# A change to a kernel

A Trainium2 kernel in raw Bass. Each change is traced through the code before it is run; then its result is given, and at the end why.

## The inputs

From the reference program:

~~~python
kernel_name = 'mk_seq_postln_d1_jaxref_r8_d602ba'
_drawn_inputs = setup_inputs
def setup_inputs(seed: int=0):
    np.random.seed(seed)
    _w = jnp.asarray
    def _L0_attn_setup():
        import jax, jax.numpy as jnp
        import numpy as np
        DIM = 128
        N_HEADS = 16
        B, T = (2, 256)
        key = jax.random.key(seed)
        ks = jax.random.split(key, 9)
        s = 1.0 / np.sqrt(DIM)
        return {'x': jax.random.normal(ks[0], (B, T, DIM), dtype=jnp.float32), 'Wq': jax.random.normal(ks[1], (DIM, DIM), dtype=jnp.float32) * s, 'bq': jnp.zeros((DIM,), dtype=jnp.float32), 'Wk': jax.random.normal(ks[2], (DIM, DIM), dtype=jnp.float32) * s, 'bk': jnp.zeros((DIM,), dtype=jnp.float32), 'Wv': jax.random.normal(ks[3], (DIM, DIM), dtype=jnp.float32) * s, 'bv': jnp.zeros((DIM,), dtype=jnp.float32), 'Wo': jax.random.normal(ks[4], (DIM, DIM), dtype=jnp.float32) * s, 'bo': jnp.zeros((DIM,), dtype=jnp.float32)}
    _L0_attn_in = _L0_attn_setup()
    def _L0_ffn_setup():
        import jax, jax.numpy as jnp
        import numpy as np
        B, S, D, E, F = (2, 128, 128, 14, 256)
        key = jax.random.key(seed)
        k0, k1, k2, k3 = jax.random.split(key, 4)
        h = jax.random.normal(k0, (B, S, D), jnp.float32)
        gate_w = jax.random.normal(k1, (E, D), jnp.float32) * 0.02
        w1 = jax.random.normal(k2, (E, D, F), jnp.float32) * (1.0 / np.sqrt(D).astype(np.float32))
        b1 = jnp.zeros((E, F), jnp.float32)
        w2 = jax.random.normal(k3, (E, F, D), jnp.float32) * (1.0 / np.sqrt(F).astype(np.float32))
        b2 = jnp.zeros((E, D), jnp.float32)
        return {'h': h, 'gate_w': gate_w, 'w1': w1, 'b1': b1, 'w2': w2, 'b2': b2}
    _L0_ffn_in = _L0_ffn_setup()
    _d = {'L0_attn_x': _L0_attn_in['x'], 'L0_attn_Wq': _L0_attn_in['Wq'], 'L0_attn_bq': _L0_attn_in['bq'], 'L0_attn_Wk': _L0_attn_in['Wk'], 'L0_attn_bk': _L0_attn_in['bk'], 'L0_attn_Wv': _L0_attn_in['Wv'], 'L0_attn_bv': _L0_attn_in['bv'], 'L0_attn_Wo': _L0_attn_in['Wo'], 'L0_attn_bo': _L0_attn_in['bo'], 'L0_ffn_gate_w': _L0_ffn_in['gate_w'], 'L0_ffn_w1': _L0_ffn_in['w1'], 'L0_ffn_b1': _L0_ffn_in['b1'], 'L0_ffn_w2': _L0_ffn_in['w2'], 'L0_ffn_b2': _L0_ffn_in['b2']}
    _x0 = _d['L0_attn_x']
    _d['L0_attn_x'] = jax.random.normal(jax.random.fold_in(jax.random.key(seed), 1), (8, 512, 128), dtype=_x0.dtype)
    del _x0
    return _d
def setup_inputs(seed=0):
    import zlib
    import numpy as np
    out = dict(_drawn_inputs(seed))
    spreads = {'L0_attn_bq': (0.0, 0.63),
     'L0_attn_bk': (0.0, 0.8),
     'L0_attn_bv': (0.0, 0.1),
     'L0_attn_bo': (0.0, 0.1),
     'L0_ffn_b1': (0.0, 0.348),
     'L0_ffn_b2': (0.0, 0.1)}
    factors = {}
    for name, (base, spread) in spreads.items():
        noise = np.random.default_rng([zlib.crc32(name.encode()), seed]).standard_normal(out[name].shape)
        drawn = base * np.exp(spread * noise) if base else spread * noise
        out[name] = jnp.asarray(drawn.astype(out[name].dtype))
    for name, factor in factors.items():
        out[name] = (out[name] * factor).astype(out[name].dtype)
    return out
~~~

## The kernel

This version passes the check below. Parts that the changes do not touch are left out, as marked.

~~~python
from contextlib import ExitStack
import concourse.bass as bass
from concourse import mybir
ALU = mybir.AluOpType
ACT = mybir.ActivationFunctionType
AX = mybir.AxisListType
F32 = mybir.dt.float32
F32R = mybir.dt.float32r
BF16 = mybir.dt.bfloat16
I32 = mybir.dt.int32
def post_ln_attention_moe(nc, x, xT, WqT, bq, WkT, bk, WvT, bv, WoT, bo, gateT, w1, b1T, w2, b2, out):
    B, T, D = x.shape
    P = 128
    H = 16
    HD = D // H
    NQ = T // P
    NG = H // 4
    E, _, F = w1.shape
# ... lines 19 to 28 left out
    WR = 4
    B1_AT, W2_AT, B2_AT, WCOLS = F, F + FC, 2 * F + FC, 2 * F + FC + D
    FIN = 4
    FIN_LAG = 2
# ... lines 33 to 38 left out
    EB = NQ * E
    with ExitStack() as ctx:
        def sb(name, shape, dt=F32):
            return ctx.enter_context(nc.sbuf_tensor(name, shape, dt))
        def sem(name):
            return ctx.enter_context(nc.semaphore(name))
        dq = nc.dram_tensor("dq", [H, HD, 8, T], BF16).ap()
        dk = nc.dram_tensor("dk", [H, HD, 8, T], BF16).ap()
        xs_dram = nc.dram_tensor("xs_dram", [DUMP + P, ROW], F32).ap()
# ... lines 48 to 53 stand in the diff
        wq_sb, wk_sb, wv_sb, wo_sb = (sb(n, [P, P]) for n in ("wq_sb", "wk_sb", "wv_sb", "wo_sb"))
        gate_sb = sb("gate_sb", [P, E])
        bq_sb, bk_sb, bv_sb = (sb(n, [P, 1]) for n in ("bq_sb", "bk_sb", "bv_sb"))
        bo_bc = sb("bo_bc", [P, D])
        experts = sb("experts", [P, E, WCOLS])
        b1_sb = sb("b1_sb", [P, E, FC])
# ... lines 60 to 72 stand in the diff
        rz = sb("rz", [P, NQ * 4])
        o_sb = sb("o_sb", [P, T])
# ... lines 75 to 83 left out
        x1s = [[sb(f"x1_{parity}_{choice}", [P, NQ, ROW]) for choice in ("first", "second")]
               for parity in ("even", "odd")]
# ... lines 86 to 88 left out
        lg = sb("lg", [P, NQ, E])
# ... lines 90 to 122 left out
        psum = ctx.enter_context(nc.psum_tensor("psum", [P, 8, T], F32))
        ps_s = psum[:, 0:4, :].rearrange("p (s k) t -> p s k t", s=2)
        ps_t = psum[:, 4:6, :]
        ps_o = psum[:, 6, :]
        ps_m = psum[:, 7, :]
        S = {n: sem(n) for n in """
# ... lines 129 to 136 stand in the diff
            gate_exp tab_link tables_ready padded gate_link
            xsT_filled xsT_copied w_copied h_filled gelu_done y_filled y_copied
            diag_ready summed clipped residual_added fin_stats fin_aggr fin_vpe fin_rstd fin_ready
            """.split()}
        ITEMS = ("m", "ot", "q", "k", "v", "on", "wo", "x1t", "lg", "rk")
        filled = {n: sem(n + "_filled") for n in ITEMS}
        drained = {n: sem(n + "_drained") for n in ITEMS}
        xs_loaded = [sem(f"xs_loaded_{r}") for r in range(STEP)]
        y_scattered = [sem(f"y_scattered_{r}") for r in range(STEP)]
        o_loaded = [sem(f"o_loaded_{u}") for u in range(FIN)]
# ... lines 147 to 168 stand in the diff
            return not isinstance(b, int) or 0 <= b < B
        def ahead(b, c, n):
            return b + (c + n) // NG, (c + n) % NG
        def owner(b, c, item):
# ... lines 173 to 185 stand in the diff
                item = MISC[ORDER[n]]
                ob, _, count = owner(bb, ORDER[n][0], item)
                if live(ob):
                    return item, count + 1
# ... lines 190 to 200 left out
        def pipeline(eng, step, count, unroll, lag, lookup=None):
# ... lines 202 to 227 left out
        def tile_live(j, count=NT):
# ... lines 229 to 242 left out
        def _(sp):
            def hold(s, n):
                sp.wait_ge(s, n)
                if not isinstance(n, int):
                    sp.sem_inc(S["sp_turn"], 1)
            sp.dma_start(xT_sb[:], xT[0]).then_inc(S["xT_loaded"], 16)
            for dst, src in ((wq_sb, WqT), (wk_sb, WkT), (bq_sb, bq), (bk_sb, bk)):
                sp.dma_start(dst[:], src).then_inc(S["const_loaded"], 16)
            sp.wait_ge(S["scratch_src"], 2)
            for dst, fill in ((dq[:, :, 6:8], 0), (dk[:, 1:HD, 6:8], 0), (dk[:, 0:1, 6:8], 1)):
                dims = dst.shape[1]
                sp.dma_start(dst.rearrange("h d r t -> h d (r t)"),
                             filler[:, fill, :].unsqueeze(1).to_broadcast([H, dims, 2 * T])
                             ).then_inc(S["scratch_set"], 16)
            def load_weights():
                sp.dma_start(xTv_sb[:], xT[0]).then_inc(S["xTv_loaded"], 16)
                for dst, src in ((wv_sb, WvT), (wo_sb, WoT), (bv_sb, bv), (gate_sb, gateT)):
                    sp.dma_start(dst[:], src).then_inc(S["weights_loaded"], 16)
                sp.dma_start(bo_bc[:], bo.to_broadcast([P, D])).then_inc(S["weights_loaded"], 16)
                sp.dma_start(b1_sb[:], b1T).then_inc(S["weights_loaded"], 16)
                sp.dma_start(experts[:, :, B2_AT:WCOLS],
                             b2.to_broadcast([P, E * D]).rearrange("p (e d) -> p e d", e=E)
                             ).then_inc(S["weights_loaded"], 16)
            def load_experts():
                sp.dma_start(experts[:, :, 0:F], w1.rearrange("e d f -> d e f")).then_inc(S["experts_loaded"], 16)
                for ch in range(FC):
                    sp.dma_start(experts[:, :, W2_AT + P * ch:W2_AT + P * ch + D],
                                 w2.rearrange("e (c p) d -> c p e d", c=FC)[ch]).then_inc(S["experts_loaded"], 16)
# ... lines 271 to 336 stand in the diff
                                     ).then_inc(S["xTv_loaded"], 16)
                    if c == 2 and live(b):
                        if not (isinstance(b, int) and b == 0):
                            hold(S["xbo_ready"], b)
                        sp.dma_start(xb[:], x[bass.ds(b, 1)].rearrange("b (i p) d -> p (b i) d", p=P)
                                     ).then_inc(S["x_loaded"], 16)
                    if c == 2 and live(b - 1):
# ... lines 344 to 349 stand in the diff
            sp.wait_ge(S["padded"], 16 * (E + 1))
            sp.wait_ge(S["scattered"], B * NQ * TOPK * 16)
# ... lines 352 to 377 left out
            for u in range(FIN):
                sp.wait_ge(out_stored[u], 16 * (B // FIN))
        @block.gpsimd
        def _(pool):
            pool.memset(ident[:], 0.0).then_inc(S["idents_ready"], 1)
# ... lines 383 to 392 stand in the diff
                               pattern=[[-1, P]], channel_multiplier=1).then_inc(S["masks_ready"], 1)
            pool.affine_select(out=tri[:], in_=tri[:], compare_op=ALU.is_gt, fill=0.0, base=0,
                               pattern=[[1, P]], channel_multiplier=-1).then_inc(S["masks_ready"], 1)
            pool.iota(rev[:], [[0, NQ], [-1, E]], base=E, channel_multiplier=0,
# ... lines 397 to 404 left out
            pool.iota(pad[:, D:ROW].bitcast(I32), [[0, ROW - D]], base=TOPK * NTOK,
                      channel_multiplier=1).then_inc(S["iota_ready"], 1)
# ... lines 407 to 409 left out
            def turn():
                pool.sem_inc(S["pool_turn"], 1)
            def reciprocal_spread(b):
                pool.wait_ge(S["aggr_ready"], NQ * (b + 1))
                turn()
                pool.tensor_scalar(vpe[:], mv[:, :, 1], EPS, None, ALU.add).then_inc(S["vpe_ready"], 1)
                pool.wait_ge(S["vpe_ready"], b + 1)
                turn()
# ... lines 418 to 435 stand in the diff
                            for upto, view in (
# ... lines 437 to 439 left out
                                pool.wait_ge(S["exp_done"], n + 5 * p + upto)
                                turn()
                                pool.affine_select(out=view, in_=view, compare_op=ALU.is_ge, fill=0.0, base=0,
                                                   pattern=[[0, view.shape[1]], [1, P]], channel_multiplier=-1
# ... lines 444 to 447 left out
                    if c == 2 and live(b):
# ... lines 449 to 455 left out
                        pool.tensor_tensor(xbo[:], xb[:], bo_bc[:].unsqueeze(1).to_broadcast([P, NQ, D]),
                                           ALU.add).then_inc(S["xbo_ready"], 1)
                    if c == 2 and live(b - 1):
                        place_ids(b - 1, 1 - odd)
                    if not live(b):
                        for p in range(2):
# ... lines 462 to 489 stand in the diff
                    turn()
                if not (isinstance(b, int) and b == 0):
                    pool.wait_ge(S["slot_ready"], b)
                    turn()
# ... lines 494 to 544 left out
        def _(act):
            def exp_bank(b, c, k):
                n = (b * NG + c) * NBANK + k
                act.wait_ge(S["st_filled"], n + 1)
                if k == 0 and not (isinstance(b, int) and b * NG + c < 2):
                    act.wait_ge(S["pv_filled"], b * NG + c - 1)
# ... lines 551 to 567 stand in the diff
                            ob, oc = ahead(b, c, -1)
                            if live(ob):
                                n = ob * NG + oc
                                act.wait_ge(S["pv_filled"], n + 1)
                                if not (isinstance(n, int) and n == 0):
                                    act.wait_ge(filled["ot"], n)
                                act.activation(oT_sb[:], ps_o, ACT.Copy).then_inc(S["oT_copied"], 1)
                        if (c, k) == (2, 7) and live(b - 1):
# ... lines 576 to 595 stand in the diff
                                act.wait_ge(S["const_ready"], 4)
                            act.activation(vst[:].rearrange("p i h w -> p (i h) w")[:, :, 0:HD],
                                           ps_m.rearrange("p (n d) -> p n d", d=HD), ACT.Copy).then_inc(drained["v"], 1)
                        if item == "on":
                            act.wait_ge(filled["on"], ob + 1)
                            if isinstance(ob, int) and ob == 0:
                                act.wait_ge(S["weights_loaded"], 16 * 7)
                            act.activation(onT_sb[:], ps_m, ACT.Identity, bias=bv_sb[:, 0:1]).then_inc(drained["on"], 1)
# ... lines 604 to 609 stand in the diff
            act.activation(lgm[:], lgm[:], ACT.Exp).then_inc(S["gate_exp"], 1)
# ... lines 611 to 630 left out
            def fin_step(i, r, _):
                q, u, _ = lagged(i, r, 0, FIN)
                if not (isinstance(q, int) and q < 2):
                    act.wait_ge(S["summed"], q - 1)
                for k in range(TOPK):
                    for n in range(NQ):
                        last = act.activation(diag[:, u % 2, k, n, :], ident[:], ACT.Copy,
                                              scale=gw[:, 4 + k, bass.ds(q * NQ + n, 1)])
                last.then_inc(S["diag_ready"], 1)
            act.wait_ge(S["gate_link"], 8)
            pipeline(act, fin_step, B, FIN, 0)
        @block.tensor
        def _(pe):
# ... lines 644 to 657 stand in the diff
                    elif u < 4:
                        diag_blocks = bank[:, 2 * P:T].rearrange("p (n w) -> p n w", w=P)
                    else:
                        diag_blocks = bank.rearrange("p (n w) -> p n w", w=2 * P)[:, :, P:2 * P]
                    pe.matmul(diag_blocks, bident[:], bmask[:, 0:diag_blocks.shape[1], :],
                              start=False, stop=True, skip_group_check=True).then_inc(S["s_filled"], 1)
# ... lines 664 to 670 stand in the diff
                for g in (2 * pair, 2 * pair + 1):
                    for j in range(NQ):
# ... lines 673 to 680 stand in the diff
                pe.wait_ge(S["masked"], 6 * n + max(PV_MASKS[j] for j in tiles))
                if 0 in tiles:
                    pe.wait_ge(drained["v"], b + 1)
                    if not (isinstance(n, int) and n == 0):
                        pe.wait_ge(drained["ot"], n)
# ... lines 686 to 692 stand in the diff
                    last.then_inc(S["pv_filled"], 1)
            def turn_back(b, c):
                n = b * NG + c
                pe.wait_ge(S["oT_copied"], n + 1)
# ... lines 697 to 717 stand in the diff
                    pe.wait_ge(S["xTv_loaded"], 16 * (ob + 1))
                    for i in range(NQ):
                        last = pe.matmul(ps_m[:, P * i:P * i + P], xTv_sb[:, P * i:P * i + P], wv_sb[:],
                                         start=True, stop=True)
                if item == "on":
                    pe.wait_ge(drained["ot"], NG * (ob + 1))
                    for i in range(NQ):
                        last = pe.transpose(ps_m[:, P * i:P * i + P], o_sb[:, P * i:P * i + P], ident[:])
                if item == "wo":
                    pe.wait_ge(drained["on"], ob + 1)
                    for i in range(NQ):
                        last = pe.matmul(ps_m[:, P * i:P * i + P], onT_sb[:, P * i:P * i + P], wo_sb[:],
# ... lines 730 to 739 left out
                if item == "rk":
                    pe.wait_ge(S["hot_ready"], ob + 1)
                    pe.matmul(ps_m[:, 0:EB], tri[:], hotb[:].rearrange("p i e -> p (i e)"), start=True, stop=False,
                              skip_group_check=True)
                    for i in range(NQ):
                        for o in range(i + 1, NQ):
                            pe.matmul(ps_m[:, E * o:E * o + E], ones[:], hotb[:, i, :], start=False, stop=False,
                                      skip_group_check=True)
                        last = pe.matmul(ps_m[:, EB:EB + E], ones[:], hotb[:, i, :], start=False, stop=(i == NQ - 1),
                                         skip_group_check=True)
                last.then_inc(filled[item], 1)
            def body(b, odd):
                for c in range(NG):
                    sb_, sc_ = ahead(b, c, 2)
                    pb_, pc_ = ahead(b, c, -1)
# ... lines 755 to 773 stand in the diff
            pe.transpose(ps_m[0:2, 0:P], tile_tab[:], ident[:]).then_inc(S["tab_T"], 1)
# ... lines 775 to 822 left out
        def _(dve):
            def linker(s, base):
                n = [0]
                def link(ins):
                    n[0] += 1
                    ins.then_inc(s, 1)
                    dve.wait_ge(s, base + n[0])
                return link
# ... lines 831 to 837 stand in the diff
                ps = ps_s[:, (c + u) % 2]
# ... lines 839 to 841 left out
                elif u < 4:
# ... lines 843 to 845 left out
                for o, i in todo:
                    last = dve.tensor_reduce(o, i, AX.X, ALU.max, negate=True)
                last.then_inc(S["s_reduced"], 1)
            def normalise(b, c):
                n = b * NG + c
                dve.wait_ge(filled["ot"], n + 1)
                if c == 0 and not (isinstance(b, int) and b == 0):
                    dve.wait_ge(filled["on"], b)
# ... lines 854 to 862 stand in the diff
                    dve.bn_stats(st[:, i, :], y[:, i, :]).then_inc(S["stats_ready"], 1)
# ... lines 864 to 868 left out
            def shared(b, c, item):
# ... lines 870 to 885 stand in the diff
                    dve.tensor_tensor(y[:].rearrange("p i d -> p (i d)"), ps_m,
                                      xbo[:].rearrange("p i d -> p (i d)"), ALU.add).then_inc(done, 1)
                if item == "lg":
                    dve.wait_ge(filled["lg"], ob + 1)
                    dve.tensor_copy(lg[:].rearrange("p i e -> p (i e)"), ps_m[:, 0:EB]).then_inc(done, 1)
                if item == "rk":
                    dve.wait_ge(filled["rk"], ob + 1)
                    dve.wait_ge(S["top_link"], NTOP * (ob + 1))
                    dve.tensor_tensor(rank[:], ps_m[:, 0:EB].rearrange("p (i e) -> p i e", i=NQ),
                                      nxt[:].unsqueeze(1).to_broadcast([P, NQ, E]), ALU.add
                                      ).then_inc(S["rank_link"], 1)
                    dve.wait_ge(S["rank_link"], 5 * ob + 1)
                    dve.tensor_tensor(nxt[:], nxt[:], ps_m[:, EB:EB + E], ALU.add).then_inc(done, 1)
# ... lines 899 to 935 left out
            def rank_part(b, part):
                link = S["rank_link"]
                if part == 0:
                    for k, t in ((0, tmp), (1, tm1)):
                        dve.tensor_tensor(t[:], hot[k][:], rank[:], ALU.mult).then_inc(link, 1)
                if part == 1:
                    for k, t in ((0, tmp), (1, tm1)):
                        dve.wait_ge(link, 5 * b + 2 + k)
                        dve.tensor_reduce(posf[:, k, :], t[:], AX.X, ALU.add).then_inc(link, 1)
                if part == 2:
                    dve.wait_ge(link, 5 * (b + 1))
                    if not (isinstance(b, int) and b == 0):
                        dve.wait_ge(S["scattered"], b * NQ * TOPK * 16)
                    dve.tensor_copy(pos[:], posf[:]).then_inc(S["pos_ready"], 1)
# ... lines 950 to 957 left out
            def body(b, odd):
                for c in range(NG):
# ... lines 960 to 966 left out
                    if isinstance(b, int) and b == B - 2 and c == 1:
# ... lines 968 to 970 left out
                    pb_, pc_ = ahead(b, c, -1)
# ... lines 972 to 977 stand in the diff
                            shared(b, c, SHARED_AT[(c, k)])
                        if (c, k) in STATS_AT and live(b - 1):
                            statistics(b - 1, STATS_AT[c, k])
                        if (c, k) == AGGR_AT and live(b - 1):
                            aggregates(b - 1)
                        if (c, k) in LN_AT and live(b - 1):
                            layernorm_rows(b - 1, LN_AT[c, k], 1 - odd)
# ... lines 985 to 997 stand in the diff
            tab = linker(S["tab_link"], 0)
            rows_of, tiles_of, upto, step_to = (tabs[:, n, :] for n in range(4))
            tab(dve.tensor_copy(first_free[:], nxt[0:1, :]))
            tab(dve.tensor_tensor(rows_of, nxt[:], reg0[:], ALU.subtract))
# ... lines 1002 to 1103 left out
~~~

## The check

Each version is built for the chip and then run in the instruction-level simulator with its race detector on. The run must end, and the outputs must be finite and agree with the reference within bounds. A version can fail by a data race, a semaphore race, a deadlock, NaN or inf, wrong values, a read of memory that it has not written, or a refusal by the build. The simulator fills memory that was never written with NaN and refuses most reads of bytes that still belong to an earlier tile. The race detector takes semaphore waits and drains, with what follows from them, as order. Queue order serves between TensorE's matmuls and transposes, except in the row-tile case below; on another engine it does not order a compute instruction's write after an earlier compute instruction's read, whatever the distance. It also counts as data races, when nothing orders them, two engines on one PSUM bank and 32-partition quadrant, reads included; two matmuls from different row tiles of one tiling mode into one bank and quadrant; and two Pool instructions in which different Q7 cores both read or both write the same 16 partitions, the cores being counted from each operand's start partition. A wait on an engine's compute instruction covers its earlier compute instructions. Most reads of SBUF or PSUM bytes last written under another tensor's name are refused, padding included.

## Change 1, to the kernel above

~~~diff
--- before.py
+++ after.py
@@ -48,6 +48,7 @@
         o_dram = nc.dram_tensor("o_dram", [TOPK * NTOK, D], F32).ap()
         ident = sb("ident", [P, P])
         bident = sb("bident", [P, P], BF16)
+        nident = sb("nident", [P, P], BF16)
         bmask = sb("bmask", [P, 2, P], BF16)
         tri = sb("tri", [P, P], BF16)
         ones = sb("ones", [P, P], BF16)
@@ -60,13 +61,11 @@
         xT_sb = sb("xT_sb", [P, T])
         xTv_sb = sb("xTv_sb", [P, T])
         part = {n: sb(n, [P, T], BF16) for n in ("q_1", "q_2", "q_3", "k_1", "k_2", "k_3")}
-        rest = {"q": sb("q_rest", [P, T]), "k": sb("k_rest", [P, T])}
         filler = sb("filler", [H, 2, 2 * T], BF16)
-        qst = sb("qst", [P, NG, 2, 2, T], BF16)
-        kst = sb("kst", [P, NG, 2, T], BF16)
+        qst = sb("qst", [P, NG, 2, T], BF16)
+        kst = sb("kst", [P, NG, 2, 2, T], BF16)
         vst = sb("vst", [P, NQ, H, 32])
         nmax = sb("nmax", [P, NG, 16])
-        nmrow = sb("nmrow", [16, 2, P])
         nmpart = sb("nmpart", [16, 2, 2, P], BF16)
         probs = sb("probs", [P, 2, 2, 5 * T])
         oT_sb = sb("oT_sb", [P, T])
@@ -129,8 +128,8 @@
             pool_turn dve_turn sp_turn const_loaded weights_loaded experts_loaded bias_placed tab_T
             idents_ready masks_ready iota_ready const_ready scratch_src scratch_set
             st_zeroed xT_loaded xTv_loaded x_loaded xbo_ready
-            q_hi_done k_hi_done q_parts k_parts qk_stored
-            m_parts m_rows st_filled exp_done s_filled s_reduced masked
+            q_parts k_parts q_left k_left q_stored k_stored m_hi
+            m_rows st_filled exp_done s_filled s_reduced masked
             pv_filled oT_copied rz_ready
             stats_ready aggr_ready vpe_ready rstd_ready x1_ready x1_ids x1b_ready xr_copied
             top_link hot_ready rank_link pos_ready scattered slot_ready
@@ -147,22 +146,24 @@
         out_stored = [sem(f"out_stored_{u}") for u in range(FIN)]
         qk_loaded = [sem(f"qk_loaded_{c}") for c in range(NG)]
         MISC = {
-            (0, 0): "q", (0, 3): "m", (0, 4): "k", (0, 8): "v",
-            (1, 0): "on", (1, 2): "m", (1, 4): "wo",
+            (0, 1): "m", (0, 2): "q", (0, 8): "v",
+            (1, 1): "m", (1, 2): "on", (1, 4): "wo",
             (2, 1): "m", (2, 3): "x1t", (2, 5): "lg",
-            (3, 1): "m", (3, 6): "rk"}
+            (3, 1): "m", (3, 2): "k", (3, 8): "rk"}
+        PART_STEP = 2
         UNIT_AT = {0: 0, 2: 1, 4: 2, 6: 3, 8: 4}
         UNIT_PARTS = ([(0, 3, 0)], [(1, 3, 0)], [(0, 2, 0), (0, 0, 3 * P)], [(1, 2, 0), (1, 0, 3 * P)],
                       [(0, 1, 0), (1, 1, 2 * P)])
         PV_AT = {1: (0,), 3: (1,), 5: (3, 2)}
         PV_MASKS = {0: 4, 1: 4, 3: 5, 2: 6}
         OT_COPY_AT, OT_AT = 6, 7
-        SHARED_AT = {(0, 2): "q", (0, 6): "k", (1, 5): "wo", (2, 6): "lg", (3, 8): "rk"}
+        SHARED_AT = {(1, 5): "wo", (2, 6): "lg", (3, 9): "rk"}
+        M_LOW_AT = 2
         STATS_AT = {(1, 6): (0, 1), (1, 7): (2, 3)}
         AGGR_AT = (1, 8)
         LN_AT = {(2, 0): (0, 1), (2, 1): (2, 3)}
         TOP_AT = {(2, 7): (0,), (2, 8): (1,), (2, 9): (2,), (3, 0): (3,), (3, 1): (4,), (3, 2): (5,), (3, 3): (6,)}
-        RANK_AT = {(3, 9): (0,), (0, 1): (1,), (0, 3): (2,)}
+        RANK_AT = {(0, 1): (0,), (0, 3): (1,), (0, 5): (2,)}
         NTOP = 13
         SCATTER_AT = {(0, 1): (0, 1), (1, 0): (2,), (1, 1): (3,), (2, 0): (4, 5), (2, 1): (6, 7)}
         def live(b):
@@ -173,13 +174,13 @@
             if item == "m":
                 bb, cc = ahead(b, c, 1)
                 return bb, cc, bb * NG + cc
-            bb = b + {"q": 1, "k": 1, "v": 0}.get(item, -1)
+            bb = b + {"q": 1, "k": 2, "v": 0}.get(item, -1)
             return bb, None, bb
         ORDER = sorted(MISC)
         def before(b, c, k):
             n = ORDER.index((c, k))
             bb = b
-            for _ in range(2 * len(ORDER)):
+            for _ in range(3 * len(ORDER)):
                 n -= 1
                 if n < 0:
                     n, bb = len(ORDER) - 1, bb - 1
@@ -271,66 +272,55 @@
             def load_stacks(b, c):
                 if not (isinstance(b, int) and b == 0):
                     hold(S["st_filled"], (b - 1) * NBANK * NG + (c + 1) * NBANK)
-                hold(S["qk_stored"], (b + 1) * 112)
-                for e in range(2):
-                    sp.dma_start(kst[:, c, e, :],
-                                 dk.rearrange("(h e c) d r t -> c e h (d r) t", h=2, e=2)[c, e]
+                hold(S["k_stored"], (b + 1) * 48)
+                for h in range(2):
+                    sp.dma_start(kst[64 * h:64 * h + 64, c, h, :, :],
+                                 dk.rearrange("(c e h) d r t -> c h (d r) e t", h=2, e=2)[c, h]
                                  ).then_inc(qk_loaded[c], 16)
-                for h in range(2):
-                    sp.dma_start(qst[64 * h:64 * h + 64, c, h, :, :],
-                                 dq.rearrange("(h e c) d r t -> c h (d r) e t", h=2, e=2)[c, h]
-                                 ).then_inc(qk_loaded[c], 16)
+                hold(S["q_stored"], (b + 1) * 48)
+                sp.dma_start(qst[:, c, :, :], dq.rearrange("(c e h) d r t -> c (h d r) e t", h=2, e=2)[c]
+                             ).then_inc(qk_loaded[c], 16)
+            def store_part(b, name, n):
+                d = (dq if name == "q" else dk).rearrange("h d r t -> (h d) r t")
+                if name == "q":
+                    rows = {1: d[:, 0:3], 2: d[:, 3:6:2], 3: d[:, 4:5]}[n]
+                else:
+                    rows = {1: d[:, 2:5], 2: d[:, 1:6:4], 3: d[:, 0:1]}[n]
+                hold(S[name + "_parts"], 3 * b + n)
+                sp.dma_start(rows, part[f"{name}_{n}"][:].unsqueeze(1).to_broadcast([P, rows.shape[1], T])
+                             ).then_inc(S[name + "_stored"], 16)
             def store_parts(b, name):
-                def rows_of(n, count):
-                    return part[f"{name}_{n}"][:].unsqueeze(1).to_broadcast([P, count, T])
-                d = (dq if name == "q" else dk).rearrange("h d r t -> (h d) r t")
-                hold(S[name + "_hi_done"], b + 2)
-                if name == "q":
-                    sp.dma_start(d[:, 0:3], rows_of(1, 3)).then_inc(S["qk_stored"], 16)
-                else:
-                    sp.dma_start(d[:, 0:6:3], rows_of(1, 2)).then_inc(S["qk_stored"], 16)
-                    sp.dma_start(d[:, 5:6], rows_of(1, 1)).then_inc(S["qk_stored"], 16)
-                hold(S[name + "_parts"], 2 * (b + 1) + 1)
-                if name == "q":
-                    sp.dma_start(d[:, 3:5], rows_of(2, 2)).then_inc(S["qk_stored"], 16)
-                else:
-                    sp.dma_start(d[:, 1:5:3], rows_of(2, 2)).then_inc(S["qk_stored"], 16)
-                hold(S[name + "_parts"], 2 * (b + 1) + 2)
-                if name == "q":
-                    sp.dma_start(d[:, 5:6], rows_of(3, 1)).then_inc(S["qk_stored"], 16)
-                else:
-                    sp.dma_start(d[:, 2:3], rows_of(3, 1)).then_inc(S["qk_stored"], 16)
+                if not (isinstance(b, int) and b == 0):
+                    for cc in range(NG):
+                        hold(qk_loaded[cc], b * 48)
+                for n in (1, 2, 3):
+                    store_part(b, name, n)
             def body(b, odd):
                 for c in range(NG):
                     nb, ncg = ahead(b, c, 3)
                     if live(nb):
-                        if isinstance(nb, int) and nb == 0:
-                            if ncg == 0:
-                                sp.wait_ge(S["scratch_set"], 16 * 3)
+                        if isinstance(nb, int) and nb == 0 and ncg == 0:
+                            sp.wait_ge(S["scratch_set"], 16 * 3)
                         load_stacks(nb, ncg)
+                    ob, oc, n = owner(b, c, "m")
+                    if live(ob):
+                        hold(drained["m"], n + 1)
+                        for row in range(2):
+                            sp.dma_start(qst[6 + row:P:64, oc, :, :].rearrange("h e (i q) -> h e i q", i=NQ),
+                                         nmpart[:, oc % 2, row, :]).then_inc(S["m_rows"], 16)
                     if isinstance(b, int) and (b, c) == (-1, 2):
                         load_weights()
                     if isinstance(b, int) and (b, c) == (0, 2):
                         load_experts()
                     if c == 0 and live(b + 1):
-                        if not (isinstance(b, int) and b < 0):
-                            for cc in range(NG):
-                                hold(qk_loaded[cc], (b + 1) * 64)
-                        store_parts(b, "q")
-                    ob, oc, n = owner(b, c, "m")
-                    if live(ob):
-                        hold(S["m_parts"], 2 * (n + 1))
-                        for row in range(2):
-                            for h in range(2):
-                                at = 64 * h + 6 + row
-                                sp.dma_start(qst[at:at + 1, oc, h, :, :].rearrange("o e (i q) -> o e i q", i=NQ),
-                                             nmpart[8 * h:8 * h + 8, oc % 2, row, :]).then_inc(S["m_rows"], 16)
-                    if c == 0 and live(b + 1):
-                        store_parts(b, "k")
+                        if not (isinstance(b, int) and b == -1):
+                            store_parts(b + 1, "q")
                         if live(b + 2):
-                            hold(filled["k"], b + 2)
+                            hold(filled["q"], b + 2)
                             sp.dma_start(xT_sb[:], xT[bass.ds(b + 2, 1)].rearrange("b d t -> (b d) t")
                                          ).then_inc(S["xT_loaded"], 16)
+                    if c == 3 and live(b + 2):
+                        store_parts(b + 2, "k")
                     if c == 1 and live(b) and live(b + 1):
                         hold(filled["v"], b + 1)
                         sp.dma_start(xTv_sb[:], xT[bass.ds(b + 1, 1)].rearrange("b d t -> (b d) t")
@@ -344,6 +334,9 @@
                         hold(S["x1_ready"], b * NQ)
                         sp.dma_start(xr[:, bass.ds((b - 1) * T, T)].rearrange("p (i d) -> p i d", i=NQ),
                                      x1s[1 - odd][0][:, :, 0:D]).then_inc(S["xr_copied"], 16)
+            for n in (1, 2, 3):
+                store_part(0, "k", n)
+                store_part(0, "q", n)
             batches(sp, body)
             pad_rows(sp, mybir.EngineType.SP, 0, E // 2)
             sp.dma_start(xs_dram[DUMP:DUMP + P, :], pad[:]).then_inc(S["padded"], 16)
@@ -383,10 +376,13 @@
             pool.memset(bmask[:], 0.0).then_inc(S["masks_ready"], 1)
             pool.memset(tri[:], 1.0).then_inc(S["masks_ready"], 1)
             pool.memset(bident[:], 0.0).then_inc(S["masks_ready"], 1)
+            pool.memset(nident[:], 0.0).then_inc(S["masks_ready"], 1)
             pool.wait_ge(S["idents_ready"], 1)
             pool.affine_select(out=ident[:], in_=ident[:], compare_op=ALU.not_equal, fill=1.0, base=0,
                                pattern=[[-1, P]], channel_multiplier=1).then_inc(S["idents_ready"], 1)
-            pool.wait_ge(S["masks_ready"], 3)
+            pool.wait_ge(S["masks_ready"], 4)
+            pool.affine_select(out=nident[:], in_=nident[:], compare_op=ALU.not_equal, fill=-1.0, base=0,
+                               pattern=[[-1, P]], channel_multiplier=1).then_inc(S["masks_ready"], 1)
             pool.affine_select(out=bmask[:], in_=bmask[:], compare_op=ALU.is_ge, fill=NEG, base=0,
                                pattern=[[0, 2], [-1, P]], channel_multiplier=1).then_inc(S["masks_ready"], 1)
             pool.affine_select(out=bident[:], in_=bident[:], compare_op=ALU.not_equal, fill=1.0, base=0,
@@ -418,18 +414,9 @@
                 pool.tensor_tensor(rstd[:], vpe[:], mhalf[:], ALU.pow).then_inc(S["rstd_ready"], 1)
             def body(b, odd):
                 for c in range(NG):
-                    mb, mc, m = owner(b, c, "m")
-                    if live(mb):
-                        split_maxima(mc, m)
-                    if c == 0 and live(b + 1):
-                        split_rest(b + 1, "q")
-                        if not live(b):
-                            split_rest(b + 1, "k")
                     if live(b):
                         n = (b * NG + c) * NBANK
                         for p in range(2):
-                            if c == 0 and p == 1 and live(b + 1):
-                                split_rest(b + 1, "k")
                             if c == 1 and p == 1 and live(b - 1):
                                 reciprocal_spread(b - 1)
                             pr = probs[:, c % 2, p, :]
@@ -462,28 +449,6 @@
                             send_rows(b, c, p, odd)
                     if c == 3 and isinstance(b, int) and b == B:
                         send(b - 1, 1 - odd, range(TOPK * NQ))
-            def split_maxima(c, n):
-                pool.wait_ge(drained["m"], n + 1)
-                turn()
-                if not (isinstance(n, int) and n < 2):
-                    pool.wait_ge(S["m_rows"], 64 * (n - 1))
-                    turn()
-                hi, lo = nmpart[:, c % 2, 0, :], nmpart[:, c % 2, 1, :]
-                pool.tensor_copy(hi, nmrow[:, c % 2, :]).then_inc(S["m_parts"], 1)
-                pool.wait_ge(S["m_parts"], 2 * n + 1)
-                turn()
-                pool.tensor_tensor(lo, nmrow[:, c % 2, :], hi, ALU.subtract).then_inc(S["m_parts"], 1)
-            def split_rest(b, name):
-                pool.wait_ge(drained[name], b + 1)
-                turn()
-                if not (isinstance(b, int) and b == 0):
-                    pool.wait_ge(S["qk_stored"], b * 112)
-                    turn()
-                left, second, third = rest[name][:], part[name + "_2"][:], part[name + "_3"][:]
-                pool.tensor_copy(second, left).then_inc(S[name + "_parts"], 1)
-                pool.wait_ge(S[name + "_parts"], 2 * b + 1)
-                turn()
-                pool.tensor_tensor(third, left, second, ALU.subtract).then_inc(S[name + "_parts"], 1)
             def place_ids(b, odd):
                 if not (isinstance(b, int) and b < 2):
                     pool.wait_ge(S["scattered"], (b - 1) * NQ * TOPK * 16)
@@ -551,17 +516,26 @@
                 p, kk = k // 5, k % 5
                 act.activation(probs[:, c % 2, p, kk * T:(kk + 1) * T], ps_t[:, k % 2, :], ACT.Exp,
                                scale=SCALE).then_inc(S["exp_done"], 1)
-            def split_hi(b, name, bias):
-                act.wait_ge(filled[name], b + 1)
-                if isinstance(b, int) and b == 0:
-                    act.wait_ge(S["const_loaded"], 64)
+            def take_part(b, name, n, bank):
+                if n == 1:
+                    act.wait_ge(filled[name], b + 1)
+                    if isinstance(b, int) and b == 0:
+                        act.wait_ge(S["const_loaded"], 64)
+                    else:
+                        act.wait_ge(S[name + "_stored"], b * 48)
                 else:
-                    act.wait_ge(S["qk_stored"], b * 112)
-                act.activation(part[name + "_1"][:], ps_m, ACT.Identity, bias=bias[:, 0:1]
-                               ).then_inc(S[name + "_hi_done"], 1)
+                    act.wait_ge(S[name + "_left"], 2 * b + n - 1)
+                act.activation(part[f"{name}_{n}"][:], bank, ACT.Identity,
+                               bias=(bq_sb if name == "q" else bk_sb)[:, 0:1]).then_inc(S[name + "_parts"], 1)
             def body(b, odd):
                 for c in range(NG):
                     for k in range(NBANK):
+                        if MISC.get((c, k - 1)) == "m" and live(owner(b, c, "m")[0]):
+                            _, oc, n = owner(b, c, "m")
+                            act.wait_ge(filled["m"], n + 1)
+                            if not (isinstance(n, int) and n < 2):
+                                act.wait_ge(S["m_rows"], 32 * (n - 1))
+                            act.activation(nmpart[:, oc % 2, 0, :], ps_m[0:16, 0:P], ACT.Copy).then_inc(S["m_hi"], 1)
                         if live(b):
                             exp_bank(b, c, k)
                         if k == OT_COPY_AT:
@@ -576,20 +550,16 @@
                             act.wait_ge(S["x1_ready"], NQ * b)
                             act.activation(x1s[1 - odd][1][:, :, 0:D], x1s[1 - odd][0][:, :, 0:D], ACT.Copy
                                            ).then_inc(S["x1b_ready"], 1)
+                        for name in ("q", "k"):
+                            for n in (1, 2, 3):
+                                if MISC.get((c, k - 1 - PART_STEP * (n - 1))) == name:
+                                    ob = owner(b, c, name)[0]
+                                    if live(ob) and not (isinstance(ob, int) and ob == 0):
+                                        take_part(ob, name, n, ps_m)
                         item = MISC.get((c, k - 1))
                         if item is None or not live(owner(b, c, item)[0]):
                             continue
                         ob = owner(b, c, item)[0]
-                        if item == "m":
-                            _, oc, n = owner(b, c, "m")
-                            act.wait_ge(filled["m"], n + 1)
-                            if not (isinstance(n, int) and n < 2):
-                                act.wait_ge(S["m_parts"], 2 * (n - 1))
-                            act.activation(nmrow[:, oc % 2, :], ps_m[0:16, 0:P], ACT.Copy).then_inc(drained["m"], 1)
-                        if item == "q":
-                            split_hi(ob, "q", bq_sb)
-                        if item == "k":
-                            split_hi(ob, "k", bk_sb)
                         if item == "v":
                             act.wait_ge(filled["v"], ob + 1)
                             if isinstance(ob, int) and ob == 0:
@@ -604,6 +574,9 @@
                         if item == "x1t":
                             act.wait_ge(filled["x1t"], ob + 1)
                             act.activation(x1T_sb[:], ps_m, ACT.Copy).then_inc(drained["x1t"], 1)
+            for n in (1, 2, 3):
+                take_part(0, "k", n, ps_t[:, 0, :])
+                take_part(0, "q", n, ps_m)
             batches(act, body)
             pad_rows(act, mybir.EngineType.Activation, E // 2, E)
             act.wait_ge(S["top_link"], NTOP * B)
@@ -644,14 +617,14 @@
             def score_unit(b, c, u):
                 n = (b * NG + c) * NUNIT + u
                 if u == 0:
-                    pe.wait_ge(qk_loaded[c], 64 * (b + 1))
+                    pe.wait_ge(qk_loaded[c], 48 * (b + 1))
                 if not (isinstance(n, int) and n < 2):
                     pe.wait_ge(S["s_reduced"], n - 1)
                 for h in range(2):
                     bank = ps_s[:, (c + u) % 2, h, :]
                     for e, i, at in UNIT_PARTS[u]:
                         w = P * (i + 1)
-                        pe.matmul(bank[:, at:at + w], qst[:, c, h, e, P * i:P * i + P], kst[:, c, e, 0:w],
+                        pe.matmul(bank[:, at:at + w], qst[:, c, e, P * i:P * i + P], kst[:, c, h, e, 0:w],
                                   start=(at == 0), stop=False, skip_group_check=True)
                     if u < 2:
                         diag_blocks = bank[:, 3 * P:T].rearrange("p (n w) -> p n w", w=P)
@@ -664,7 +637,7 @@
             def score_bank(b, c, k):
                 n = (b * NG + c) * NBANK + k
                 if k == 0:
-                    pe.wait_ge(S["m_rows"], 64 * (b * NG + c + 1))
+                    pe.wait_ge(S["m_rows"], 32 * (b * NG + c + 1))
                 if not (isinstance(n, int) and n < 2):
                     pe.wait_ge(S["exp_done"], n - 1)
                 pair, kk = k // 5, k % 5
@@ -673,8 +646,8 @@
                         at, w = seg(g, j)
                         if at // T == kk:
                             last = pe.matmul(ps_t[:, k % 2, at % T:at % T + w],
-                                             kst[:, c, g % 2, P * j:P * j + P],
-                                             qst[:, c, pair, g % 2, P * j:T], start=True, stop=True)
+                                             kst[:, c, g % 2, pair, P * j:P * j + P],
+                                             qst[:, c, pair, P * j:T], start=True, stop=True)
                 last.then_inc(S["st_filled"], 1)
             def pv(b, c, tiles):
                 n = b * NG + c
@@ -686,7 +659,7 @@
                 for j in tiles:
                     for g in range(4):
                         at, w = seg(g, j)
-                        last = pe.matmul(ps_o[32 * g:32 * g + 32, P * j:T], vst[:, j, 4 * g + c, :],
+                        last = pe.matmul(ps_o[32 * g:32 * g + 32, P * j:T], vst[:, j, 4 * c + g, :],
                                          probs[:, c % 2, g // 2, at:at + w], start=(j == 0), stop=(j == 2),
                                          skip_group_check=True)
                 if 2 in tiles:
@@ -697,21 +670,33 @@
                 for i in range(NQ):
                     last = pe.transpose(ps_o[:, P * i:P * i + P], oT_sb[:, P * i:P * i + P], ident[:])
                 last.then_inc(filled["ot"], 1)
+            def project(b, name, bank):
+                if isinstance(b, int) and b == 0:
+                    pe.wait_ge(S["const_loaded"], 64)
+                pe.wait_ge(S["xT_loaded"], 16 * (b + 1))
+                pe.matmul(bank, (wq_sb if name == "q" else wk_sb)[:], xT_sb[:], start=True, stop=True,
+                          skip_group_check=True).then_inc(filled[name], 1)
+            def take_off(b, name, n, bank):
+                if isinstance(b, int) and b == 0:
+                    pe.wait_ge(S["masks_ready"], 5)
+                pe.wait_ge(S[name + "_parts"], 3 * b + n)
+                pe.matmul(bank, nident[:], part[f"{name}_{n}"][:], start=False, stop=True, skip_group_check=True
+                          ).then_inc(S[name + "_left"], 1)
             def shared(b, c, k, item, odd):
                 ob, oc, n = owner(b, c, item)
-                if not live(ob):
+                if not live(ob) or (item in ("q", "k") and isinstance(ob, int) and ob == 0):
                     return
                 prev = before(b, c, k)
-                if prev is not None:
+                if prev is not None and prev[0] in ("q", "k"):
+                    pe.wait_ge(S[prev[0] + "_parts"], 3 * prev[1])
+                elif prev is not None:
                     pe.wait_ge(drained[prev[0]], prev[1])
                 if item == "m":
                     pe.wait_ge(S["s_reduced"], NUNIT * (n + 1))
                     last = pe.transpose(ps_m[0:16, 0:P], nmax[:, oc, :], ident[:])
                 if item in ("q", "k"):
-                    if isinstance(ob, int) and ob == 0:
-                        pe.wait_ge(S["const_loaded"], 64)
-                    pe.wait_ge(S["xT_loaded"], 16 * (ob + 1))
-                    last = pe.matmul(ps_m, (wq_sb if item == "q" else wk_sb)[:], xT_sb[:], start=True, stop=True)
+                    project(ob, item, ps_m)
+                    return
                 if item == "v":
                     if isinstance(ob, int) and ob == 0:
                         pe.wait_ge(S["weights_loaded"], 16 * 7)
@@ -755,19 +740,32 @@
                     if isinstance(b, int) and b == -1 and c == 2:
                         pe.wait_ge(S["st_zeroed"], 2)
                         pe.wait_ge(S["idents_ready"], 2)
-                        pe.wait_ge(S["masks_ready"], 6)
+                        pe.wait_ge(S["masks_ready"], 8)
                         pe.wait_ge(S["const_ready"], 4)
                     for k in range(NBANK):
                         if live(b):
                             score_bank(b, c, k)
                         if k in UNIT_AT and live(sb_):
                             score_unit(sb_, sc_, UNIT_AT[k])
+                        if MISC.get((c, k)) == "m":
+                            shared(b, c, k, "m", odd)
                         if k in PV_AT and live(pb_):
                             pv(pb_, pc_, PV_AT[k])
                         if k == OT_AT and live(pb_):
                             turn_back(pb_, pc_)
-                        if (c, k) in MISC:
+                        if (c, k) in MISC and MISC[(c, k)] != "m":
                             shared(b, c, k, MISC[(c, k)], odd)
+                        for name in ("q", "k"):
+                            for n in (1, 2):
+                                if MISC.get((c, k - PART_STEP * n)) == name:
+                                    ob = owner(b, c, name)[0]
+                                    if live(ob) and not (isinstance(ob, int) and ob == 0):
+                                        take_off(ob, name, n, ps_m)
+            project(0, "k", ps_t[:, 0, :])
+            project(0, "q", ps_m)
+            for n in (1, 2):
+                take_off(0, "k", n, ps_t[:, 0, :])
+                take_off(0, "q", n, ps_m)
             batches(pe, body)
             pe.wait_ge(drained["rk"], B)
             pe.wait_ge(S["tab_link"], TAB_STEPS)
@@ -831,7 +829,7 @@
             dve.memset(filler[:, 0, :], 0.0).then_inc(S["scratch_src"], 1)
             dve.memset(filler[:, 1, :], 1.0).then_inc(S["scratch_src"], 1)
             for h in range(2):
-                dve.memset(qst[64 * h:64 * h + 64, :, 1 - h, :, :], 0.0).then_inc(S["st_zeroed"], 1)
+                dve.memset(kst[64 * h:64 * h + 64, :, 1 - h, :, :], 0.0).then_inc(S["st_zeroed"], 1)
             def reduce_unit(b, c, u):
                 n = (b * NG + c) * NUNIT + u
                 dve.wait_ge(S["s_filled"], 2 * n + 2)
@@ -854,9 +852,14 @@
                 turned = ps_o.rearrange("p (n w) -> p n w", w=32)
                 dve.reciprocal(rz[:].unsqueeze(2), turned[:, :, HD:HD + 1]).then_inc(S["rz_ready"], 1)
                 dve.wait_ge(S["rz_ready"], n + 1)
-                o = o_sb[:].rearrange("p (n c d) -> p n c d", c=NG, d=HD)[:, :, c, :]
-                dve.tensor_tensor(o, turned[:, :, 0:HD], rz[:].unsqueeze(2).to_broadcast([P, NQ * 4, HD]),
+                o = o_sb[:].rearrange("p (i c g d) -> p c i g d", i=NQ, c=NG, d=HD)[:, c]
+                dve.tensor_tensor(o, ps_o.rearrange("p (i g w) -> p i g w", i=NQ, w=32)[:, :, :, 0:HD],
+                                  rz[:].rearrange("p (i g) -> p i g", i=NQ).unsqueeze(3).to_broadcast([P, NQ, 4, HD]),
                                   ALU.mult).then_inc(drained["ot"], 1)
+            def low_maxima(c, n):
+                dve.wait_ge(S["m_hi"], n + 1)
+                dve.tensor_tensor(nmpart[:, c % 2, 1, :], ps_m[0:16, 0:P], nmpart[:, c % 2, 0, :], ALU.subtract
+                                  ).then_inc(drained["m"], 1)
             def statistics(b, rows):
                 dve.wait_ge(drained["wo"], b + 1)
                 for i in rows:
@@ -870,16 +873,7 @@
                 ob, oc, n = owner(b, c, item)
                 if not live(ob):
                     return
-                first = isinstance(ob, int) and ob == 0
                 done = drained[item]
-                if item in ("q", "k"):
-                    dve.wait_ge(S[item + "_hi_done"], ob + 1)
-                    bias = bq_sb if item == "q" else bk_sb
-                    if not first:
-                        dve.wait_ge(S[item + "_parts"], 2 * ob)
-                    dve.scalar_tensor_tensor(out=rest[item][:], in0=ps_m, scalar=bias[:, 0:1],
-                                             in1=part[item + "_1"][:], op0=ALU.add,
-                                             op1=ALU.subtract).then_inc(done, 1)
                 if item == "wo":
                     dve.wait_ge(filled["wo"], ob + 1)
                     dve.wait_ge(S["xbo_ready"], ob + 1)
@@ -972,6 +966,9 @@
                     for k in range(NBANK):
                         if k in UNIT_AT and live(sb_):
                             reduce_unit(sb_, sc_, UNIT_AT[k])
+                        if k == M_LOW_AT and live(owner(b, c, "m")[0]):
+                            _, oc, n = owner(b, c, "m")
+                            low_maxima(oc, n)
                         if k == OT_AT and live(pb_):
                             normalise(pb_, pc_)
                         if (c, k) in SHARED_AT:
@@ -985,13 +982,12 @@
                         if (c, k) in TOP_AT and live(b - 1):
                             for part in TOP_AT[c, k]:
                                 top_part(b - 1, part)
-                        rb = b - 1 if c == 3 else b - 2
-                        if (c, k) in RANK_AT and live(rb):
+                        if (c, k) in RANK_AT and live(b - 2):
                             for n in RANK_AT[c, k]:
-                                rank_part(rb, n)
-                            if c == 3 and isinstance(b, int) and b == B:
-                                rank_part(rb, 1)
-                                rank_part(rb, 2)
+                                rank_part(b - 2, n)
+                        if (c, k) == (3, 9) and isinstance(b, int) and b == B:
+                            for n in range(3):
+                                rank_part(b - 1, n)
             batches(dve, body)
             dve.wait_ge(S["iota_ready"], 7)
             dve.wait_ge(drained["rk"], B)
~~~

### Trace

1. The diff, hunk by hunk.
 - Adds `nident` (bf16, 256 bytes a partition). Drops `rest` (4096 bytes) and `nmrow` (1024 bytes). `qst` becomes `[P, NG, 2, T]` and `kst` `[P, NG, 2, 2, T]`.
 - Semaphores: `q_left`, `k_left`, `q_stored`, `k_stored` and `m_hi` replace `q_hi_done`, `k_hi_done`, `qk_stored` and `m_parts`.
 - `MISC` moves q to (0,2), k to (3,2), and m to slot 1 in every group. `owner` gives k the batch b+2.
 - SP: `load_stacks` makes three DMAs, and `store_part`/`store_parts` are rewritten. K is stored at c == 3 and Q at c == 0, with a prologue for batch 0.
 - Pool: builds `nident`; the splits are removed.
 - ACT: `take_part` on `ps_m` (bank 7) or `ps_t[:, 0]` (bank 4), and the high maxima.
 - PE: `project`, `take_off`, and swapped stacks in the score matmuls; head order in `pv` changes.
 - DVE: zeroes `kst` halves; `normalise` reindexed; `low_maxima`; rank parts moved.

2. Pool masks. Four memsets come first, then `pool.wait_ge(S["masks_ready"], 4)`, then `nident` is the first select and raises the count to 5. `take_off` for batch 0 waits for 5, and PE later waits for 8, which is four memsets plus four selects. This closes.

3. Arithmetic of the split. `take_part` n = 1 writes bf16(ps + bias). `take_off` adds `nident` times that part with `start=False`. The next read gives ps - part1 + bias. By the Trainium skill's PSUM page, a matmul without `first_mm` adds where the bits are set. `project` with `start=True` wrote all 512 columns of the bank, so the bits are set. Does another matmul enter bank 7 between? Q runs at slots 2, 4, 6 and the next item is v at 8; K runs at 2, 4, 6 of c = 3 and rk follows at 8. No printed item intervenes.

4. Order of the split. PE waits for `q_parts` at 3b+n before subtracting, and ACT waits for `q_left` at 2b+n-1 before reading. For b = 1: parts reach 4, left 3, parts 5, left 4, parts 6. The follower v waits for `S["q_parts"], 3 * prev[1]`, where `prev[1]` is count+1 = 2, hence 6. The PE and ACT accesses of the bank are ordered.

5. Prologue banks. K for batch 0 uses `ps_t[:, 0, :]`. The first `score_bank(0,0,0)` overwrites it behind `m_rows` of 32. Its stacks came through `k_stored` of 48, which needed `k_parts` of 3, so the last ACT read precedes it. For `ps_m`, m at (-1,3,1) finds q of batch 0 as its predecessor and waits for `q_parts` of 3. Both close.

6. Maxima. PE fills m at slot 1. ACT at slot 2 waits `filled["m"]` and writes `nmpart[..., 0, :]`. DVE at slot 2 waits `m_hi`, subtracts with a single PSUM input, and increments `drained["m"]`. SP holds for that before two DMAs of 16, so `m_rows` gains 32 per group, matching `32 * (b * NG + c + 1)`. Reuse of a slot waits `32 * (n - 1)`. At (3,1), PE then takes k at slot 2 behind `drained["m"]`. No cycle appears: DVE's `reduce_unit` at slot 2 needs unit 1, which PE issues before its slot-2 `shared`.

7. Stack views. In `dq` viewed as `(c e h) d r t`, h is the innermost head factor, with stride HD*8*T, so `(h d r)` is one uniform run of 128 rows. The K view merges d and r for 64 rows. The destinations are `qst[:, c]` and `kst[64h:64h+64, c, h]`, while DVE zeroes `kst[64h:64h+64, :, 1 - h]`, which is disjoint. Head 4c+2e+h is what `pv` reads as `4 * c + g` with g = 2*pair + g%2. In the score matmul, pair indexes e and g%2 indexes h, so they agree.

8. Counts on the loads. `load_stacks` issues two K DMAs and one Q DMA on `qk_loaded[c]`, 48 per batch, and PE waits for `48 * (b + 1)`. The stored counts gain three times 16 per batch, and loads wait for `(b + 1) * 48`. These agree.

9. Does SP issue those loads before it waits for them? `ahead(b, c, 3)` with NG = 4 gives, in body b: c = 0 loads (b, 3); c = 1 loads (b+1, 0); c = 2 loads (b+1, 1); c = 3 loads (b+1, 2).
 - Q: at c == 0, `store_parts(b + 1, "q")` holds every `qk_loaded[cc]` for `(b+1) * 48`. In body 0 that is 48 on each; (0,0), (0,1) and (0,2) were loaded in body -1, and (0,3) was issued at the start of this same trip. This closes.
 - K: at c == 3, `store_parts(b + 2, "k")` holds every `qk_loaded[cc]` for `(b+2) * 48`. In body -1 the argument is 1, so the exemption for b equal to 0 does not apply, and the holds are `qk_loaded[0..3] >= 48`.
 - By then SP has issued (0,0) at c = 1, (0,1) at c = 2 and (0,2) at c = 3. The load of (0,3) stands in body 0, c = 0, behind this wait on the same SP stream.

10. Can another instruction raise `qk_loaded[3]`? The three `.then_inc(qk_loaded[c], 16)` in `load_stacks` are its only printed increments, and the prologue calls only `store_part(0, ...)`, which increments the stored semaphores. The count is 0 and the wait wants 48. SP stops in the trip (b, c) = (-1, 3). The condition `live(b + 2)` is true there, since batch 1 is below B = 8.
 A middle trip shows the same: in body 2, c = 3, `store_parts(4, "k")` wants `qk_loaded[3] >= 192`, while loads of batches 0 to 2 give 144 and batch 3's (3,3) comes in body 3. The order of `batches` is partly unseen, but no forward order of bodies puts (b+1, 3) ahead of c = 3 in body b.

11. Consequences. PE in body 0, c = 1 calls `score_unit(0, 3, 0)` and waits for `qk_loaded[3]` of 48, so it stalls too; ACT and DVE stall behind it. Even earlier SP duties, such as the m rows for group (0,1), issued in body 0, c = 0, never run, so PE waits for `m_rows` of 64 at `score_bank(0, 1, 0)`.

12. Could a race be reported earlier? `xT_sb` is reloaded after `filled["q"]` of 1, and PE issued the prologue's k before q. In the prologue, part buffers are written once. At (-1,3), ACT's `take_part(1, "k", 1, ...)` waits for `k_stored` of 48, which the prologue stores satisfy, so overwriting part 1 is ordered. The strided destination `qst[6 + row:P:64, ...]` steps dim 0 only, which suits the DMA page's rule on partitions. Memory shrinks overall for these buffers, since the two stacks trade sizes. Nothing found precedes the stall.

13. Weighing. The split, the bank order and the head permutation hold together. The fault is the K store at c == 3, which waits for a load that SP itself issues one trip later. It is met on every schedule, in the first body. The forecast is a deadlock.

Verdict before the run: it deadlocks (chance of passing: 3 in 100).

### Result

The version deadlocked.

~~~text
DeadlockException: Deadlock detected!
simulate(): machine quiescent with 19 timeline(s) still parked — deadlock:
  core 0 I-106: parked on SemWait { wait: SyncWait { sync_type: semaphore, id: 233, ant_name: Some("qk_loaded_3"), wait_mode: sem_ge_imm, wait_value: Some(48), wait_reg: None }, receive_overhead_ns: 0 }
  core 0 I-1211: parked on SemWait { wait: SyncWait { sync_type: semaphore, id: 128, ant_name: Some("exp_done"), wait_mode: sem_ge_imm, wait_value: Some(14), wait_reg: None }, receive_overhead_ns: 8 }
  core 0 I-2559: parked on SemWait { wait: SyncWait { sync_type: semaphore, id: 127, ant_name: Some("st_filled"), wait_mode: sem_ge_imm, wait_value: Some(11), wait_reg: None }, receive_overhead_ns: 8 }
  core 0 I-4389: parked on SemWait { wait: SyncWait { sync_type: semaphore, id: 126, ant_name: Some("m_rows"), wait_mode: sem_ge_imm, wait_value: Some(64), wait_reg: None }, receive_overhead_ns: 12 }
  core 0 I-8169: parked on SemWait { wait: SyncWait { sync_type: semaphore, id: 129, ant_name: Some("s_filled"), wait_mode: sem_ge_imm, wait_value: Some(32), wait_reg: None }, receive_overhead_ns: 7 }
[cut]
~~~

## Trying a fix

Step 9 of the trace found it. I-106 is SP's `hold(qk_loaded[cc], b * 48)` with cc = 3 and b = 1, reached through `store_parts(b + 2, "k")`; the m_rows 64 wait follows from it. The K store must stand after the load of stack 3.

~~~diff
--- before.py
+++ after.py
@@ -315,4 +315,5 @@
                     if c == 0 and live(b + 1):
                         if not (isinstance(b, int) and b == -1):
+                            store_parts(b + 1, "k")
                             store_parts(b + 1, "q")
                         if live(b + 2):
@@ -320,6 +321,4 @@
                             sp.dma_start(xT_sb[:], xT[bass.ds(b + 2, 1)].rearrange("b d t -> (b d) t")
                                          ).then_inc(S["xT_loaded"], 16)
-                    if c == 3 and live(b + 2):
-                        store_parts(b + 2, "k")
                     if c == 1 and live(b) and live(b + 1):
                         hold(filled["v"], b + 1)
~~~

In body b, c = 0, SP issues the load of (b, 3) before it stores K of batch b + 1, so the hold of 48 * (b + 1) can be met. ACT filled those parts in the previous body, and the next K split waits for a store issued at c = 0. Every batch is still stored once and no buffer grows. The remaining risk is a race or wrong values in code that the deadlock kept from running, such as the reordered heads. Chance of passing: 80 in 100.

The patched version passed the check.

The run confirms that the deadlock is gone and that no second fault stood behind it in the simulator; the patched version was not run on a chip. The patch cures the fault: the store of K still waits until all four loads of the previous batch have read `dk`, and the wait can now be met. It gives up the K store at c == 3, issued now one trip later, while the split stays there.

## Why change 1 failed

`dk` is a single copy, so batch b + 1's K may overwrite it only after batch b's four stacks have been read. That need is real, but the wait can be met only where SP has already issued all four loads, the last being (b, 3) at c = 0 of body b. Before the change, the holds on `qk_loaded` and both stores stood at c == 0 after that load. The change kept the hold and moved the K store ahead of the load it names.

A chip would hang too: the unsatisfiable wait stands in the code, and the Trainium skill's page on debugging hangs names such waits as a cause.

The trace in hindsight. The forecast was right. Steps 9 and 10 decided it. One detail in step 11 is false: "PE in body 0, c = 1 calls `score_unit(0, 3, 0)` and waits for `qk_loaded[3]` of 48". At k = 0 `score_bank` stands before `score_unit`, so PE stops at `m_rows` 64 and never reaches that call, as the message shows; the same step then names that wait. The result settles that nothing was reported before the stall, and the patched version's pass bears out that the split, the bank order and the head permutation hold. Step 10 set aside the unseen order of `batches`, and the message bears it out for the first body.

To carry over. When a store is moved earlier in a rotated loop, count which loads the issuing queue has already issued at that point, group by group; a wait for a load that stands later on the same queue can never be met, so the store must stay behind the last load of what it overwrites.
